# A change to a kernel

A Trainium2 kernel in raw Bass. Each change is traced through the code before it is run; then its result is given, and at the end why.

## The inputs

From the reference program:

~~~python
kernel_name = 'mk_prb_d1_jaxref_r4_0970cb'
_drawn_inputs = setup_inputs
def setup_inputs(seed: int=0):
    np.random.seed(seed)
    _w = jnp.asarray
    def _L0_attn_setup():
        import jax, jax.numpy as jnp
        import numpy as np
        B, L, D = (2, 512, 256)
        H, HD = (16, 64)
        LD = 64
        key = jax.random.key(seed)
        ks = jax.random.split(key, 6)
        s = lambda fan_in: 1.0 / np.sqrt(fan_in)
        x_bld = jax.random.normal(ks[0], (B, L, D), dtype=jnp.float32)
        Wq = jax.random.normal(ks[1], (D, H, HD), dtype=jnp.float32) * s(D)
        Wkv_down = jax.random.normal(ks[2], (D, LD), dtype=jnp.float32) * s(D)
        Wk_up = jax.random.normal(ks[3], (LD, H, HD), dtype=jnp.float32) * s(LD)
        Wv_up = jax.random.normal(ks[4], (LD, H, HD), dtype=jnp.float32) * s(LD)
        Wout = jax.random.normal(ks[5], (H, HD, D), dtype=jnp.float32) * s(H * HD)
        return {'x_bld': x_bld, 'Wq': Wq, 'Wkv_down': Wkv_down, 'Wk_up': Wk_up, 'Wv_up': Wv_up, 'Wout': Wout}
    _L0_attn_in = _L0_attn_setup()
    def _L0_ffn_setup():
        import jax, jax.numpy as jnp
        import numpy as np
        D_MODEL = 256
        key = jax.random.key(seed)
        k_x, k_w, k_a1, k_a2 = jax.random.split(key, 4)
        x = jax.random.normal(k_x, (4, 512, D_MODEL), dtype=jnp.float32)
        weight = jax.random.normal(k_w, (D_MODEL, D_MODEL), dtype=jnp.float32) * 0.02
        aux_weight1 = jax.random.normal(k_a1, (D_MODEL, D_MODEL), dtype=jnp.float32) * 0.02
        aux_weight2 = jax.random.normal(k_a2, (D_MODEL, D_MODEL), dtype=jnp.float32) * 0.02
        bias = jnp.zeros((D_MODEL,), dtype=jnp.float32)
        return {'x': x, 'weight': weight, 'aux_weight1': aux_weight1, 'aux_weight2': aux_weight2, 'bias': bias}
    _L0_ffn_in = _L0_ffn_setup()
    _d = {'L0_attn_x_bld': _L0_attn_in['x_bld'], 'L0_attn_Wq': _L0_attn_in['Wq'], 'L0_attn_Wkv_down': _L0_attn_in['Wkv_down'], 'L0_attn_Wk_up': _L0_attn_in['Wk_up'], 'L0_attn_Wv_up': _L0_attn_in['Wv_up'], 'L0_attn_Wout': _L0_attn_in['Wout'], 'L0_ffn_weight': _L0_ffn_in['weight'], 'L0_ffn_aux_weight1': _L0_ffn_in['aux_weight1'], 'L0_ffn_aux_weight2': _L0_ffn_in['aux_weight2'], 'L0_ffn_bias': _L0_ffn_in['bias']}
    _x0 = _d['L0_attn_x_bld']
    _d['L0_attn_x_bld'] = jax.random.normal(jax.random.fold_in(jax.random.key(seed), 1), (8, 1024, 256), dtype=_x0.dtype)
    del _x0
    return _d
def setup_inputs(seed=0):
    import zlib
    import numpy as np
    out = dict(_drawn_inputs(seed))
    spreads = {'L0_ffn_bias': (0.0, 0.1)}
    factors = {}
    for name, (base, spread) in spreads.items():
        noise = np.random.default_rng([zlib.crc32(name.encode()), seed]).standard_normal(out[name].shape)
        drawn = base * np.exp(spread * noise) if base else spread * noise
        out[name] = jnp.asarray(drawn.astype(out[name].dtype))
    for name, factor in factors.items():
        out[name] = (out[name] * factor).astype(out[name].dtype)
    return out
~~~

## The kernel

This version passes the check below. Parts that the changes do not touch are left out, as marked.

~~~python
import itertools
from contextlib import ExitStack
import concourse.bass as bass
from concourse import mybir
ALU = mybir.AluOpType
ACT = mybir.ActivationFunctionType
# ... lines 7 to 12 stand in the diff
HEADS, HD = 16, 64
OCTET = 8
OCTETS = HEADS // OCTET
PAIRS = OCTET // 2
MAX_BANKS = 3
QUADRANTS, WIDTH, QUARTER = 4, P // 4, 2 * BANK // 4
LOWEST = -3.0e38
EPS = 1e-5
SEGMENT_BLOCKS = [[3, 7, 4, 0], [5, 6, 2, 1]]
PLACE = {0: 0, 3: 1, 4: 2, 7: 3, 1: 0, 2: 1, 5: 2, 6: 3}
BLOCKS = 8
SEGMENTS = 2 * OCTETS
UNITS = 4 * SEGMENTS
# ... lines 26 to 32 stand in the diff
    return 0 if block in SEGMENT_BLOCKS[0] else 1
def octet_of(unit):
    return unit % UNITS // OCTET
def first_step(unit):
    n, r = divmod(unit, UNITS)
    return n * STEPS + sum(block_of(u) + 1 for u in range(r))
def key_block(unit, s):
    return block_of(unit) if s == 0 else s - 1
def max_chunks(unit):
# ... lines 42 to 68 stand in the diff
        self.max_free, self.max_end, self.turned = [], {}, set(range(AHEAD))
        self.y_copied, self.normal, self.xn, self.turned_x = {-1: 0.0}, {}, {}, {}
        self.q_ready = {(0, j): 0.0 for j in range(PAIRS)}
# ... lines 72 to 78 stand in the diff
        self.f = [(b * STEPS + s * SEG_STEPS + 3 * k + 1, (b, i)) for b in range(batches)
                  for s in range(2) for k, i in enumerate(SEGMENT_BLOCKS[s])]
        self.x_at = [(b * STEPS + 2 * SEG_STEPS - 4, b + 1) for b in range(batches - 1)]
    def p0_items(self, b):
        at, out = b * STEPS, []
        for s in range(SEGMENTS):
            seg, more = b * SEGMENTS + s + 1, b + 1 < self.batches
            t = at + s * SEG_STEPS
            if s == SEGMENTS - 1 and more:
                t -= 6
                turns = [("T", (b + 1, c, half)) for half in range(2) for c in range(2)]
                rest = [("K", (b + 1, 0)), ("K", (b + 1, 1)), ("KN", b + 1)]
                out += [(t + 1.2 * n, *item) for n, item in enumerate(turns + rest)]
                t += 9
            if s < SEGMENTS - 1 or more:
                out += [(t + (1.5 if s == SEGMENTS - 1 else 2) * j, "Q", (seg, j)) for j in range(PAIRS)]
        return out
    def run(self, engine, ready, times):
        start = max(self.free[engine], ready)
        self.free[engine] = start + times[0]
# ... lines 99 to 107 stand in the diff
        self.free["PE"] = start + turn + takes
        return start + turn + late
    def after(self, when, kind, key):
        self.later.append((when, kind, key))
        self.later.sort(key=lambda item: item[0])
    def flush(self):
        while self.later and self.later[0][0] <= self.free["PE"] + 100:
            when, kind, key = self.later.pop(0)
            self.plan.append((kind, key))
            if kind in ("QL", "TL", "KL"):
                self.p0_free = self.run("DVE", when, DVE_TIME[kind])
                if kind == "TL":
                    self.turned_x[key] = self.p0_free
            elif kind == "FT":
                self.after(self.run("ACT", when, ACT_TIME[kind]), "FA", key)
            elif kind == "FA":
                self.run("DVE", when, DVE_TIME[kind])
                self.added.add(key)
            elif kind == "X":
                end = self.run("SP", when, (150, LANDING[kind]))
                for k in range(4):
                    self.after(end + 1000 * k, "LN0", (key, k))
            elif kind == "LN0":
                end = self.run("DVE", when, DVE_TIME[kind])
# ... lines 132 to 141 stand in the diff
            elif kind == "LN4":
                self.xn[key] = self.run("DVE", when, DVE_TIME[kind])
            elif kind in ("RG", "RO", "RB"):
                end = self.run("SP", when, (150, LANDING[kind]))
                self.after(end, {"RG": "RC", "RO": "RB", "RB": "NM"}[kind], key)
            elif kind == "RC":
                self.after(self.run("DVE", when, DVE_TIME[kind]), "RO", key)
            elif kind == "NM":
                self.normal[key] = self.run("DVE", when, DVE_TIME[kind])
                self.outs.append((self.n_st / 2, key))
    def choices(self):
# ... lines 153 to 171 left out
        else:
            if self.turns:
                out.append((max(self.max_end[self.turns[0]], self.p1_free), now - 9, self.place_mt))
            if self.outs and self.block_added(self.outs[0][1]):
                at, u = self.outs[0]
# ... lines 177 to 184 left out
        elif self.n_p0 < len(self.p0):
            at, kind, key = self.p0[self.n_p0]
# ... lines 187 to 196 left out
    def p0_ready(self, kind, key):
        if kind == "T":
            b, c, half = key
# ... lines 200 to 207 left out
    def place_st(self, ready):
        t, g = divmod(self.n_st, 2)
        u, s = self.steps[t]
        self.plan.append(("ST", (t, u, s, g)))
        end = self.run("ACT", self.on_pe("ST", ready), ACT_TIME["ST"])
        self.exp.append(end)
        self.masked.append(self.run("POOL", end, (670, 720) if s == 0 else (1320, 1370)))
        self.n_st += 1
        if g == 1 and s == block_of(u):
            self.sums.append((self.masked[-1], u))
    def place_max(self, ready):
        u, h, k0, w = self.maxima[self.n_max]
        self.plan.append(("MAX", self.maxima[self.n_max]))
# ... lines 221 to 227 stand in the diff
        self.n_max += 1
        if last:
            self.max_end[u] = self.max_free[-1]
            self.turns.append(u)
    def place_mt(self, ready):
        u = self.turns.pop(0)
        self.plan.append(("MT", u))
        self.turned.add(u)
        self.p1_free = self.run("ACT", self.on_pe("MT", ready), ACT_TIME["MT"])
        self.rows[u] = self.run("SP", self.p1_free, (150, LANDING["MT"]))
    def place_o(self, ready):
        self.open["P1"] = self.outs.pop(0)[1]
        self.plan.append(("O0", self.open["P1"]))
# ... lines 241 to 247 left out
        key = self.f[self.n_f][1]
# ... lines 249 to 258 left out
    def place_p0(self, ready):
        at, kind, key = self.p0[self.n_p0]
        self.n_p0 += 1
        if kind in ("Q", "K"):
# ... lines 263 to 271 left out
        else:
            self.after(end, "TL", key)
            self.p0_free = 1e12
            b, c, half = key
            if c == 1 and half == 0:
                for k in range(2, 4):
                    self.after(end + 1000 * (k - 2), "LN4", (b, k))
    def place_p0_half(self, ready):
        kind, key = self.open.pop("P0")
        self.plan.append((kind, key))
        end = self.run("ACT", self.on_pe(kind, ready), ACT_TIME[kind])
        self.after(end, kind + "L", key)
        self.p0_free = 1e12
        if kind == "Q":
            self.q_ready[key] = self.run("SP", end, (200, LANDING["Q"]))
    def pv_ready(self, t):
        u, s = self.steps[t]
        if s:
# ... lines 290 to 296 stand in the diff
                break
            if s == block_of(u) and u >= Y_SLOTS and u - Y_SLOTS not in self.normal:
                break
            n, at = n + 1, at + 846
            if s == block_of(u):
                return n, True
        return n, False
    def place_pvs(self, n):
        for t in range(self.n_pv, self.n_pv + n):
            u, s = self.steps[t]
            self.plan.append(("PV", (t, u, s)))
            end = self.on_pe("PV", self.pv_ready(t))
# ... lines 309 to 314 left out
    def sum_ready(self):
        if not self.sums or "P1" in self.open:
            return 1e12
        at, u = self.sums[0]
        return max(at, self.p1_free) if u < Y_SLOTS or u - Y_SLOTS in self.out else 1e12
    def build(self):
        total = len(self.steps)
        while True:
# ... lines 323 to 358 left out
            else:
                pick = min(found, key=lambda c: c[0])
                if self.later and self.later[0][0] < pick[0]:
                    self.free["PE"] = max(self.free["PE"], self.later[0][0] + 1)
                    continue
            pick[2](pick[0])
        return self.plan
def two_parts(kind, key):
    return [(kind + "0", key), (kind, key)]
def body_plan(batches):
# ... lines 369 to 377 stand in the diff
    plan += [("TL", (0, c, half)) for half in range(2) for c in range(2)]
    plan += [("W", "fold wqk 0"), *two_parts("K", (0, 0)), ("KL", (0, 0))]
    plan += [*two_parts("K", (0, 1)), ("KL", (0, 1)), ("W", "fold wqk 1"), ("KN", 0)]
# ... lines 381 to 388 stand in the diff
    def __init__(self, plan):
        self.at = {}
        n = {}
        for kind, key in plan:
            group = "P0" if kind in P0_ITEMS else "P1" if kind in P1_ITEMS else kind
            for name in {group, kind}:
                self.at[name, kind, key] = n.get(name, 0)
                n[name] = n.get(name, 0) + 1
    def has(self, kind, key):
        return (kind, kind, key) in self.at
    def of(self, kind, key):
        return self.at[kind, kind, key]
# ... lines 401 to 404 left out
def build(nc, x, Wq, Wkv_down, Wk_up, Wv_up, Wout, weight, aux1, aux2, bias, out):
    B, L, D = x.shape
# ... lines 407 to 410 left out
    with ctx:
        def sb(name, shape, dt=F32):
            return ctx.enter_context(nc.sbuf_tensor(name, shape, dt))
        names = []
        def sem(name):
            names.append(ctx.enter_context(nc.semaphore(name)))
            return names[-1]
# ... lines 418 to 430 left out
        norm = sb("norm", [P, Y_SLOTS, BANK])
        wqk_hi = sb("wqk_hi", [P, C, HEADS * LATENT], F32R)
        wqk_lo = sb("wqk_lo", [P, C, HEADS * LATENT], F32R)
        wvo = sb("wvo", [P, HEADS // 2, D])
        wff_hi = sb("wff_hi", [P, C, D], F32R)
        wff_lo = sb("wff_lo", [P, C, D], F32R)
        wkv_hi = sb("wkv_hi", [P, C, 2 * LATENT], F32R)
        wkv_lo = sb("wkv_lo", [P, C, 2 * LATENT], F32R)
        bias_all = sb("bias_all", [P, D])
        ident = sb("ident", [P, P])
        ident_f = sb("ident_f", [P, LATENT])
        ident2 = sb("ident2", [P, LATENT], F32R)
        ones = sb("ones", [P, WIDTH])
        causal = sb("causal", [P, BANK])
        maxima = sb("maxima", [P, 4, OCTET, 2])
        joined = sb("joined", [P, 4, OCTET])
        ff = sb("ff", [P, 2, D])
# ... lines 448 to 453 stand in the diff
        ps = ctx.enter_context(nc.psum_tensor("ps", [P, 8, BANK], F32))
        st_bank = [ps[:, i, :] for i in range(ST_BANKS)]
        max_bank = [ps[:, ST_BANKS + i, :] for i in range(MAX_BANKS)]
        y_bank, p1_bank = ps[:, 5, :], ps[:, 7, :]
        wq_banks = [ps[:, n, :] for n in (2, 3, 4, 7)]
        wk_bank = ps[:, 5, :]
        wkv_loaded = sem("wkv_loaded")
        wqk_loaded = sem("wqk_loaded")
        others_loaded = sem("others_loaded")
        consts_made = sem("consts_made")
        w_full = sem("w_full")
        w_copied = sem("w_copied")
# ... lines 466 to 473 stand in the diff
        p0_free = sem("p0_free")
        q_twice = [sem(f"q_twice{j}") for j in range(PAIRS)]
        max_full = sem("max_full")
        max_free = sem("max_free")
        max_joined = sem("max_joined")
        row_ready = sem("row_ready")
        row_placed = [sem(f"row_placed{i}") for i in range(4)]
        st_full = sem("st_full")
        exp_done = sem("exp_done")
        pool_done = sem("pool_done")
        pv_done = sem("pv_done")
        y_copied = sem("y_copied")
        p1_full = sem("p1_full")
        p1_free = sem("p1_free")
        sums_gathered = [sem(f"sums_gathered{i}") for i in range(Y_SLOTS)]
        recip_done = sem("recip_done")
        recips_out = [sem(f"recips_out{i}") for i in range(Y_SLOTS)]
        recips_spread = [sem(f"recips_spread{i}") for i in range(Y_SLOTS)]
        y_normal = sem("y_normal")
        tanh_done = sem("tanh_done")
        ff_added = sem("ff_added")
        stored = [sem(f"stored{s}") for s in range(2)]
# ... lines 496 to 498 left out
        acc_flat = acc[:, :, :].rearrange("p a n -> p (a n)")
# ... lines 500 to 514 left out
        def load_all(sp):
# ... lines 516 to 527 left out
            ):
                sp.dma_start(dst, src).then_inc(signal, 16)
# ... lines 530 to 550 left out
        def fold_on_pe(pe, what, p0_uses):
            def square(bank, left, right):
                for c in range(C):
                    for k in range(C):
                        last = nc.tensor.matmul(ps[:, bank, c * D:(c + 1) * D],
                                                left[:, k, c * P:(c + 1) * P], right[:, k, :],
                                                start=(k == 0), stop=(k == C - 1))
                last.then_inc(w_full, 1)
            def wvo_bank(bank, n):
                for h in range(4 * n, 4 * n + 4):
                    r, at = (h % 2) * HD, (h // 2 % 2) * D
                    last = nc.tensor.matmul(ps[r:r + LATENT, bank, at:at + D],
                                            wvT[r:r + HD, h // 2, :], wout_in[r:r + HD, h // 2, :],
                                            start=True, stop=True)
                last.then_inc(w_full, 1)
            def transposes(dst, pieces):
                for n, piece in enumerate(pieces):
                    rows = piece.shape[0]
                    last = nc.tensor.transpose(dst[:, n * rows:(n + 1) * rows], piece,
                                               ident[0:rows, 0:rows])
                last.then_inc(w_full, 1)
# ... lines 572 to 579 left out
            elif what in ("fold wqk 0", "fold wqk 1"):
                pe.wait_ge(w_copied, 5)
                c = int(what[-1])
                for g in range(2):
                    r = g * HD
                    for j in range(HEADS // 2):
                        last = nc.tensor.matmul(
                            wq_banks[2 * c + g][:, j * LATENT:(j + 1) * LATENT],
                            wqT[r:r + HD, j, c * P:(c + 1) * P], wkT[r:r + HD, j, :],
                            start=True, stop=True)
                    last.then_inc(w_full, 1)
            elif what == "turn others":
                pe.wait_ge(p0_free, p0_uses - 2)
                pe.wait_ge(others_loaded, 96)
                transposes(ps[:, 5, :], [wv_in[:, j * P:(j + 1) * P] for j in range(HEADS // 2)])
# ... lines 595 to 604 stand in the diff
                pe.wait_ge(w_copied, 15)
                square(6, wT, aux12)
                wvo_bank(5, 3)
        def fold_on_act(act, what):
            def copied(n, dst, bank, **scale):
                act.wait_ge(w_full, n)
                nc.scalar.activation(dst, bank, ACT.Copy, **scale).then_inc(w_copied, 1)
            def wvo_part(n):
                return wvo[:, 2 * n:2 * n + 2, :].rearrange("p j d -> p (j d)")
            if what == "turn wq":
                wqT_flat = wqT.rearrange("p j d -> p (j d)")
                for n in range(4):
                    copied(n + 1, wqT_flat[:, n * BANK:(n + 1) * BANK], wq_banks[n])
            elif what == "turn wk":
                copied(5, acc_flat[:, 0:512], wk_bank)
            elif what in ("fold wqk 0", "fold wqk 1"):
                for n in range(2 * int(what[-1]), 2 * int(what[-1]) + 2):
                    copied(6 + n, *wqk_part(wqk_hi, n), scale=HD ** -0.5)
            elif what == "turn others":
# ... lines 624 to 631 stand in the diff
                copied(17, wff_hi[:, :, :].rearrange("p c n -> p (c n)"), ps[:, 6, :])
                copied(18, wvo_part(3), ps[:, 5, :])
        def wqk_part(w, n):
            return (w[:, n // 2, :].rearrange("p (j g n) -> p j g n", g=2, n=LATENT)
                    [:, :, n % 2, :], wq_banks[n].rearrange("p (j n) -> p j n", n=LATENT))
        CONSTANTS = 10
        def fold_on_dve(dve, what):
            both = [slice(r * LATENT, (r + 1) * LATENT) for r in range(2)]
            if what == "casts":
# ... lines 641 to 646 left out
            elif what == "residuals":
# ... lines 648 to 652 left out
                for i in range(2):
                    for half in range(2):
                        nc.vector.tensor_scalar(
                            k_ones[i][LATENT:LATENT + 1, half * BANK:(half + 1) * BANK],
                            causal[64:65, :], 0.0, 1.0, ALU.mult, ALU.add).then_inc(w_split, 1)
            elif what in ("fold wqk 0", "fold wqk 1"):
                for n in range(2 * int(what[-1]), 2 * int(what[-1]) + 2):
                    lo, bank = wqk_part(wqk_lo, n)
                    dve.wait_ge(w_copied, 6 + n)
# ... lines 662 to 665 left out
            elif what == "fold wff":
                dve.wait_ge(w_copied, 17)
# ... lines 668 to 670 left out
        def tensor_program(pe, plan, p0_banks):
            count = Count(plan)
            n_max = n_p0 = n_p1 = 0
            def three_passes(dst, weights, moving, chunks=range(C)):
                for c in chunks:
                    for n, (a, b) in enumerate(((0, 0), (0, 1), (1, 0))):
                        last = nc.tensor.matmul(dst, weights(a, c), moving(b, c),
# ... lines 678 to 686 left out
            for kind, key in plan:
                p0_bank = p0_banks[n_p0 % len(p0_banks)]
                if kind == "ST":
# ... lines 690 to 697 left out
                    if n >= ST_BANKS:
                        pe.wait_ge(exp_done, n - ST_BANKS + 1)
# ... lines 700 to 706 left out
                elif kind == "PV":
                    t, unit, s = key
                    par = unit // UNITS % 2
                    for g in range(2):
# ... lines 711 to 716 left out
                        last = nc.tensor.matmul(y_bank[g * LATENT:(g + 1) * LATENT, :],
                                                latent[par][:, key_block(unit, s), :],
                                                probs[:, t % PT_SLOTS, g * BANK:(g + 1) * BANK],
                                                start=(s == 0), stop=(s == block_of(unit)))
                    last.then_inc(pv_done, 1)
                elif kind == "MAX":
# ... lines 723 to 726 left out
                    if count.has("Q", (seg, h // 2)):
                        n = count.of("Q", (seg, h // 2))
                        pe.wait_ge(q_twice[h // 2], 32 * (n // PAIRS + 1))
                    nc.tensor.matmul(max_bank[n_max % MAX_BANKS][:, 0:w], q_hi[seg % 2][:, h, columns(unit)],
                                     k_hilo[par][:, k0:k0 + w], start=True,
                                     stop=True).then_inc(max_full, 1)
# ... lines 733 to 738 stand in the diff
                        pe.wait_ge(max_joined, count_joined(plan, key))
                    peaks = (maxima[:, key % 4, :, 0] if block_of(key) < 4
                             else joined[:, key % 4, :])
                    nc.tensor.transpose(p1_bank[0:OCTET, 0:P], peaks,
                                        ident[:, :]).then_inc(p1_full, 1)
                    n_p1 += 1
                elif kind == "R":
                    p1_ready()
                    last_step = first_step(key) + block_of(key)
                    pe.wait_ge(pool_done, 2 * last_step + 2)
                    for i in range(QUADRANTS):
# ... lines 750 to 752 left out
                        last = nc.tensor.matmul(p1_bank[i * WIDTH:(i + 1) * WIDTH, 0:QUARTER],
                                                ones[:, :], src, start=True, stop=True)
                    last.then_inc(p1_full, 1)
                    n_p1 += 1
                elif kind in ("O0", "O"):
# ... lines 758 to 760 left out
                    for j in (0, 1) if kind == "O0" else (2, 3):
                        last = nc.tensor.matmul(p1_bank[:, 0:D], norm[:, key % Y_SLOTS, j * P:(j + 1) * P],
                                                wvo[:, octet_of(key) * PAIRS + j, :],
                                                start=(j == 0), stop=(j == PAIRS - 1))
                    if kind == "O":
                        last.then_inc(p1_full, 1)
                        n_p1 += 1
                elif kind == "F":
                    p1_ready()
                    tok = slice(key[1] * P, (key[1] + 1) * P)
                    three_passes(p1_bank[:, 0:D], lambda a, c: (xT_hi, xT_lo)[a][:, c, tok],
                                 lambda b, c: (wff_hi, wff_lo)[b][:, c, :]).then_inc(p1_full, 1)
                    n_p1 += 1
# ... lines 774 to 780 stand in the diff
                                                   ident[:, :])
                    last.then_inc(p0_full, 1)
                    n_p0 += 1
                elif kind in ("K0", "K"):
                    if kind == "K0":
                        if count.has("W", "residuals"):
                            pe.wait_ge(w_split, CONSTANTS)
                        p0_ready()
                        pe.wait_ge(p0_free, count.p0("T", (key[0], 1, 1)) + 1)
                    tok = slice(key[1] * HALF, (key[1] + 1) * HALF)
                    last = three_passes(p0_bank, lambda a, c: (wkv_hi, wkv_lo)[a][:, c, :],
                                        lambda b, c: (xT_hi, xT_lo)[b][:, c, tok],
                                        chunks=[0 if kind == "K0" else 1])
                    if kind == "K":
                        last.then_inc(p0_full, 1)
                        n_p0 += 1
                elif kind == "KN":
                    p0_ready()
                    pe.wait_ge(p0_free, count.p0("K", (key, 1)) + 1)
                    for kb in range(BLOCKS):
                        last = nc.tensor.matmul(p0_bank[:, kb * LATENT:(kb + 1) * LATENT],
                                                k_hilo[key % 2][:, kb * P:(kb + 1) * P],
                                                ident2[:, :], start=True, stop=True)
                    last.then_inc(p0_full, 1)
# ... lines 805 to 807 left out
                elif kind in ("Q0", "Q"):
# ... lines 809 to 813 left out
                    at = (seg % SEGMENTS // 2 * PAIRS + j) * P
                    last = three_passes(p0_bank, lambda a, c: (wqk_hi, wqk_lo)[a][:, c, at:at + P],
                                        lambda b, c: x_blocks((xT_hi, xT_lo)[b], c, seg),
                                        chunks=[0 if kind == "Q0" else 1])
                    if kind == "Q":
                        last.then_inc(p0_full, 1)
# ... lines 820 to 826 left out
        def scalar_program(act, plan, p0_banks):
# ... lines 828 to 831 left out
            for kind, key in plan:
                if kind == "ST":
# ... lines 834 to 836 left out
                    if g == 0 and old >= 0:
# ... lines 838 to 840 left out
                        if diagonal and block_of(old_unit) == 0:
                            act.wait_ge(p1_full, count.p1("R", old_unit) + 1)
# ... lines 843 to 849 left out
                elif kind == "PV" and key[2] == block_of(key[1]):
                    t, unit, s = key
                    act.wait_ge(pv_done, t + 1)
                    if unit >= Y_SLOTS:
                        act.wait_ge(y_normal, unit - Y_SLOTS + 1)
                    nc.scalar.activation(y[:, unit % Y_SLOTS, :], y_bank, ACT.Copy).then_inc(y_copied, 1)
                elif kind == "MT":
# ... lines 857 to 860 left out
                    nc.scalar.activation(neg_rows[:, n % 4, :], p1_bank[0:OCTET, 0:P], ACT.Copy,
                                         scale=-1.0).then_inc(p1_free, 1)
                elif kind == "R":
                    act.wait_ge(p1_full, count.p1(kind, key) + 1)
                    if key >= Y_SLOTS:
                        act.wait_ge(p1_full, count.p1("O", key - Y_SLOTS) + 1)
                    nc.scalar.activation(norm[:, key % Y_SLOTS, 0:QUARTER], p1_bank[:, 0:QUARTER],
                                         ACT.Copy).then_inc(p1_free, 1)
                elif kind == "FT":
                    n = count.of("F", key)
                    act.wait_ge(p1_free, count.p1("F", key) + 1)
                    nc.scalar.activation(ff[:, n % 2, :], ff[:, n % 2, :],
# ... lines 873 to 881 stand in the diff
                    if kind == "T":
                        b, c, half = key
                        nc.scalar.activation(xT_hi[:, c, half * HALF:(half + 1) * HALF], p0_bank,
                                             ACT.Copy).then_inc(p0_hi, 2)
                    elif kind == "K":
                        par, tok = key[0] % 2, slice(key[1] * HALF, (key[1] + 1) * HALF)
                        nc.scalar.activation(k_hilo[par][:, tok], p0_bank,
                                             ACT.Copy).then_inc(p0_hi, 1)
                        nc.scalar.activation(k_ones[par][0:LATENT, tok], p0_bank[0:LATENT, :],
# ... lines 891 to 904 left out
        def vector_program(dve, plan, p0_banks):
            count = Count(plan)
            n_max = n_chain = 0
            def chained(ins):
                nonlocal n_chain
                n_chain += 1
                ins.then_inc(ln_chain, 1)
                dve.wait_ge(ln_chain, n_chain)
            for kind, key in plan:
                if kind == "MAX":
# ... lines 915 to 917 left out
                    if h == 0 and k0 == 0 and count.has("MT", unit - 4):
                        dve.wait_ge(p1_full, count.p1("MT", unit - 4) + 1)
                    if k0 + w == (block_of(unit) + 1) * P:
                        nc.vector.tensor_tensor_reduce(
                            bank, bank, causal[:, BANK - w:BANK], 1.0, LOWEST, ALU.add,
                            ALU.max, maxima[:, unit % 4, h, 0:1]).then_inc(max_free, 1)
                        ends = h == OCTET - 1
                    else:
                        nc.vector.tensor_reduce(maxima[:, unit % 4, h, 1:2], bank, AX.X,
# ... lines 927 to 929 left out
                    if ends and k0 > 0:
                        dve.wait_ge(max_free, n_max)
                        nc.vector.tensor_reduce(joined[:, unit % 4, :], maxima[:, unit % 4, :, :],
                                                AX.X, ALU.max).then_inc(max_joined, 1)
                elif kind == "RC":
                    slot = key % Y_SLOTS
                    dve.wait_ge(sums_gathered[slot], 16 * (key // Y_SLOTS + 1))
                    nc.vector.reciprocal(row_sums[:, slot, :],
# ... lines 938 to 944 stand in the diff
                elif kind == "O":
                    i = block_of(key)
                    dve.wait_ge(p1_full, count.p1(kind, key) + 1)
                    if octet_of(key) == 0:
                        dve.wait_ge(ff_added, count.of("FA", (key // UNITS, i)) + 1)
                    else:
                        dve.wait_ge(p1_free, count.p1("O", key - OCTET) + 1)
                    nc.vector.tensor_tensor(acc[:, i, :], acc[:, i, :], p1_bank[:, 0:D],
                                            ALU.add).then_inc(p1_free, 1)
                elif kind == "F":
                    n = count.of("F", key)
# ... lines 956 to 958 left out
                    nc.vector.tensor_tensor(ff[:, n % 2, :], bias_all[:, :], p1_bank[:, 0:D],
                                            ALU.add).then_inc(p1_free, 1)
                elif kind == "FA":
# ... lines 962 to 964 left out
                    if b > 0:
                        dve.wait_ge(stored[segment_kind(i)], 16 * b * BLOCKS // 2)
                    nc.vector.tensor_tensor(acc[:, i, :], x_in[:, i, :], ff[:, n % 2, :],
                                            ALU.add).then_inc(ff_added, 1)
                elif kind == "W":
                    fold_on_dve(dve, key)
                elif kind == "LN0":
                    b, k = key
                    dve.wait_ge(x_loaded, 16 * (count.of("LN1", b) + 1))
                    for i in (2 * k, 2 * k + 1):
                        last = nc.vector.bn_stats(stats[:, i, :], x_in[:, i, :])
                    chained(last)
                elif kind == "LN1":
# ... lines 978 to 989 stand in the diff
                    chained(nc.vector.tensor_scalar(ln[:, 3, :], ln[:, 4, :], -0.5, 1.5, ALU.mult,
                                                    ALU.add))
                    chained(nc.vector.tensor_tensor(ln[:, 1, :], ln[:, 2, :], ln[:, 3, :],
                                                    ALU.mult))
                elif kind == "LN4":
                    b, k = key
                    if k >= 2:
                        dve.wait_ge(p0_full, count.p0("T", (b, 1, 0)) + 1)
                    elif b > 1:
                        dve.wait_ge(p0_full, count.p0("T", (b - 1, 1, 1)) + 1)
                    for i in (2 * k, 2 * k + 1):
                        last = nc.vector.tensor_scalar(xn[:, i % 4, :], x_in[:, i, :],
                                                       mean_var[:, i, 0:1], ln[:, 1, i:i + 1],
                                                       ALU.subtract, ALU.mult)
                    last.then_inc(xn_ready, 1)
                elif kind in ("TL", "KL", "QL"):
# ... lines 1006 to 1008 left out
                    if kind == "TL":
                        b, c, half = key
# ... lines 1011 to 1019 left out
                    elif kind == "QL":
                        seg, j = key
                        for g in range(2):
                            rows = slice(g * LATENT, (g + 1) * LATENT)
                            last = nc.vector.tensor_tensor(
                                q_lo[seg % 2][0:LATENT, 2 * j + g, :], p0_bank[rows, :],
                                q_hi[seg % 2][rows, 2 * j + g, :].bitcast(F32), ALU.subtract)
                        last.then_inc(p0_free, 1)
        def gpsimd_program(pool, plan):
            count = Count(plan)
            for kind, key in plan:
# ... lines 1031 to 1033 left out
                slot = t % PT_SLOTS
# ... lines 1035 to 1043 left out
                if s == 1:
                    if g == 0 and unit >= SUM_SLOTS:
                        pool.wait_ge(p1_full, count.p1("R", unit - SUM_SLOTS) + 1)
# ... lines 1047 to 1050 left out
                nc.gpsimd.tensor_tensor(sums, other, probs[:, slot, part],
                                        ALU.add).then_inc(pool_done, 1)
        def sync_program(sp, plan):
            count = Count(plan)
            for kind, key in plan:
                if kind == "Q":
                    seg, j = key
                    sp.wait_ge(p0_hi, 2 * count.p0(kind, key) + 2)
# ... lines 1059 to 1064 left out
                elif kind == "MT":
                    n = count.of(kind, key)
                    sp.wait_ge(p1_free, count.p1(kind, key) + 1)
                    row = q_lo[key // 4 % 2][LATENT:LATENT + 1, :, columns(key)]
                    sp.dma_start(row.bitcast(F32),
                                 neg_rows[:, n % 4, :].bitcast(F32)).then_inc(row_placed[n % 4], 16)
                elif kind == "RG":
                    slot = key % Y_SLOTS
                    sp.wait_ge(p1_free, count.p1("R", key) + 1)
                    sp.dma_start(row_sums[:, slot, :], norm[0:P:WIDTH, slot, 0:QUARTER]
                                 ).then_inc(sums_gathered[slot], 16)
                elif kind == "RO":
                    slot = key % Y_SLOTS
                    sp.wait_ge(recip_done, count.of("RC", key) + 1)
                    sp.dma_start(recips[slot], row_sums[:, slot, :]).then_inc(recips_out[slot], 16)
# ... lines 1080 to 1088 stand in the diff
                    sp.dma_start(out[key // UNITS, i * P:(i + 1) * P, :],
                                 acc[:, i, :]).then_inc(stored[segment_kind(i)], 16)
                elif kind == "X":
                    sp.wait_ge(ff_added, BLOCKS * key)
                    sp.dma_start(x_in[:, :, :], x[key].rearrange("(i p) d -> p i d", p=P)
                                 ).then_inc(x_loaded, 16)
            for j in range(PAIRS):
                sp.wait_ge(q_twice[j], 32 * sum(k == "Q" and key[1] == j for k, key in plan))
            turned = sum(k == "MT" for k, _ in plan)
            for i in range(min(4, turned)):
                sp.wait_ge(row_placed[i], 16 * ((turned - i + 3) // 4))
            outputs = sum(k == "O" and octet_of(u) == 1 for k, u in plan)
            if outputs:
                for s in range(2):
                    sp.wait_ge(stored[s], 16 * outputs // 2)
        def run(plan, p0_banks, load=None, make_constants=None):
            with nc.Block() as block:
                @block.tensor
                def _(pe):
                    tensor_program(pe, plan, p0_banks)
                @block.scalar
                def _(act):
                    scalar_program(act, plan, p0_banks)
                @block.vector
                def _(dve):
                    vector_program(dve, plan, p0_banks)
                @block.gpsimd
                def _(pool):
                    if make_constants:
                        make_constants(pool)
                    gpsimd_program(pool, plan)
                @block.sync
                def _(sp):
                    if load:
                        load(sp)
                    sync_program(sp, plan)
            nc.all_engine_barrier(sems_to_clear=range(names[0].num, names[-1].num + 1))
# ... lines 1126 to 1144 left out
~~~

## The check

Each version is built for the chip and then run in the instruction-level simulator with its race detector on. The run must end, and the outputs must be finite and agree with the reference within bounds. A version can fail by a data race, a semaphore race, a deadlock, NaN or inf, wrong values, a read of memory that it has not written, or a refusal by the build. The simulator fills memory that was never written with NaN and refuses most reads of bytes that still belong to an earlier tile. The race detector takes semaphore waits and drains, with what follows from them, as order. Queue order serves between TensorE's matmuls and transposes, except in the row-tile case below; on another engine it does not order a compute instruction's write after an earlier compute instruction's read, whatever the distance. It also counts as data races, when nothing orders them, two engines on one PSUM bank and 32-partition quadrant, reads included; two matmuls from different row tiles of one tiling mode into one bank and quadrant; and two Pool instructions in which different Q7 cores both read or both write the same 16 partitions, the cores being counted from each operand's start partition. A wait on an engine's compute instruction covers its earlier compute instructions. Most reads of SBUF or PSUM bytes last written under another tensor's name are refused, padding included.

## Change 1, to the kernel above

~~~diff
--- before.py
+++ after.py
@@ -7,6 +7,7 @@
 AX = mybir.AxisListType
 F32 = mybir.dt.float32
 F32R = mybir.dt.float32r
+I32 = mybir.dt.int32
 P = 128
 BANK = 512
 LATENT = 64
@@ -26,7 +27,7 @@
 STEPS = OCTETS * BLOCKS * (BLOCKS + 1) // 2
 SEG_STEPS = STEPS // SEGMENTS
 AHEAD = 1
-ST_BANKS, PT_SLOTS, Y_SLOTS, SUM_SLOTS = 2, 6, 3, 3
+ST_BANKS, PT_SLOTS, Y_SLOTS, SUM_SLOTS = 2, 7, 3, 2
 def block_of(unit):
     return SEGMENT_BLOCKS[unit // 4 % 2][unit % 4]
 def segment_kind(block):
@@ -42,27 +43,28 @@
     keys = (block_of(unit) + 1) * P
     cuts = [(0, min(keys, BANK))] + ([(BANK, keys - BANK)] if keys > BANK else [])
     return [(unit, h, k0, w) for h in range(OCTET) for k0, w in cuts]
-PE_TIME = {"ST": (462, 665), "PV": (846, 1070), "R": (510, 730), "MT": (60, 330), "O0": (864, 1100),
+PE_TIME = {"ST": (462, 665), "PV": (846, 1070), "R": (462, 680), "MT": (60, 330), "O0": (864, 1100),
            "O": (864, 1100), "F": (708, 920), "T": (440, 660), "K0": (693, 900), "K": (693, 900),
            "KN": (900, 1100), "Q0": (693, 900), "Q": (693, 900)}
 ACT_TIME = {"ST": (510, 650), "PV": (510, 650), "MT": (255, 310), "R": (330, 450),
-            "FT": (420, 470), "LN2": (4000, 1800), "T": (510, 650), "K": (1180, 1300),
+            "FT": (420, 470), "T": (510, 650), "K": (1180, 1300),
             "KN": (510, 650), "Q": (1230, 1300)}
-DVE_TIME = {"QL": (1300, 1400), "TL": (620, 720), "KL": (670, 770), "O": (350, 480),
-            "F": (340, 450), "FA": (700, 950), "RC": (850, 1000), "NM": (750, 900),
-            "LN0": (800, 900), "LN1": (1500, 1600), "LN3": (2000, 2200), "LN4": (700, 1300)}
+DVE_TIME = {"QL": (1300, 1400), "TL": (620, 720), "KL": (670, 770), "O": (390, 520),
+            "F": (390, 520), "FA": (700, 950), "RC": (970, 1050), "NM": (750, 900),
+            "LN0": (800, 900), "LN1": (2000, 2200), "LN4": (700, 1300)}
 LANDING = {"Q": 2900, "MT": 2300, "X": 6000, "RG": 2600, "RO": 2200, "RB": 4300}
-NARROW = ("PV", "R")
-INTO_NARROW, OUT_OF_NARROW = 145, 205
-BATCH = 3
+WIDTHS = {"PV": 64, "R": 32}
+INTO_PAIRS, INTO_QUADS, OUT_OF_TILES = 155, 100, 205
+BATCH = 4
 SOON = 60
+LEAD = 12
 class Order:
     def __init__(self, batches):
         self.batches, self.units = batches, batches * UNITS
         self.steps = [(u, s) for u in range(self.units) for s in range(block_of(u) + 1)]
         self.plan, self.later = [], []
         self.free = dict.fromkeys(("PE", "ACT", "DVE", "POOL", "SP"), 0.0)
-        self.narrow = False
+        self.width = P
         self.n_st = self.n_pv = self.n_max = self.n_p0 = self.n_f = 0
         self.exp, self.masked, self.pv = [], [], []
         self.rows = {u: 0.0 for u in range(AHEAD)}
@@ -72,7 +74,8 @@
         self.p0_free = self.p1_free = 0.0
         self.open = {}
         self.maxima = [c for u in range(AHEAD, self.units) for c in max_chunks(u)]
-        self.max_at = list(itertools.accumulate([c[3] / (OCTET * P) for c in self.maxima], initial=0))
+        self.max_at = list(itertools.accumulate([c[3] / (OCTET * P) for c in self.maxima],
+                                                initial=sum(block_of(u) + 1 for u in range(AHEAD)) - LEAD))
         self.turns, self.sums, self.outs = [], [], []
         self.summed, self.out, self.added, self.kn = set(), set(), set(), {0}
         self.p0 = [item for b in range(batches) for item in self.p0_items(b)]
@@ -99,9 +102,9 @@
         return start + times[1]
     def on_pe(self, kind, ready, times=None):
         takes, late = times or PE_TIME[kind]
-        narrow = kind in NARROW
-        turn = (INTO_NARROW if narrow else OUT_OF_NARROW) if narrow != self.narrow else 0
-        self.narrow = narrow
+        width = WIDTHS.get(kind, P)
+        turn = {P: OUT_OF_TILES, 64: INTO_PAIRS, 32: INTO_QUADS}[width] if width != self.width else 0
+        self.width = width
         start = max(self.free["PE"], ready)
         if ready > self.free["PE"]:
             start += 90
@@ -132,10 +135,6 @@
                 if key[1] == 3:
                     self.after(end, "LN1", key[0])
             elif kind == "LN1":
-                self.after(self.run("DVE", when, DVE_TIME[kind]), "LN2", key)
-            elif kind == "LN2":
-                self.after(self.run("ACT", when, ACT_TIME[kind]), "LN3", key)
-            elif kind == "LN3":
                 end = self.run("DVE", when, DVE_TIME[kind])
                 for k in range(2):
                     self.after(end + 1000 * k, "LN4", (key, k))
@@ -221,7 +220,7 @@
         slot = max(0.42 * w + 16, 112)
         end = self.on_pe("MAX", ready, (slot, 0.84 * w + 0))
         whole = k0 + w == (block_of(u) + 1) * P
-        dve = (w + 80) / 0.96 if whole else 605
+        dve = (w + 100) / 0.96 if whole else 610
         last = h == OCTET - 1 and whole
         dve += 200 if last and k0 else 0
         self.max_free.append(self.run("DVE", end, (dve, dve + (180 if whole else 130))))
@@ -290,7 +289,7 @@
             return max(self.exp[2 * t: 2 * t + 2])
         return max(*self.masked[2 * t: 2 * t + 2], self.y_copied.get(u - 1, 1e12))
     def pv_batch(self):
-        n, at = 0, self.free["PE"] + INTO_NARROW
+        n, at = 0, self.free["PE"] + INTO_PAIRS
         for t in range(self.n_pv, self.n_st // 2):
             u, s = self.steps[t]
             if self.pv_ready(t) > at + SOON:
@@ -369,9 +368,9 @@
     return Order(batches).build()
 def first_plan():
     plan = [("LN0", (0, k)) for k in range(4)]
-    plan += [("LN1", 0), ("LN2", 0), ("W", "casts"), ("LN3", 0)]
+    plan += [("LN1", 0)]
     plan += [("LN4", (0, k)) for k in range(2)]
-    plan += [("W", "turn wq"), ("W", "residuals"), ("T", (0, 0, 0)), ("T", (0, 1, 0)),
+    plan += [("W", "turn wq"), ("W", "casts"), ("W", "residuals"), ("T", (0, 0, 0)), ("T", (0, 1, 0)),
              ("W", "turn wk")]
     plan += [("LN4", (0, k)) for k in range(2, 4)]
     plan += [("T", (0, c, 1)) for c in range(2)]
@@ -381,8 +380,9 @@
     for j in range(PAIRS):
         plan += two_parts("Q", (0, j)) + [("QL", (0, j - 1))] * (j > 0)
     maxima = [("MAX", c) for u in range(AHEAD) for c in max_chunks(u)]
-    return (plan + [("W", "turn others")] + maxima[:2] + [("QL", (0, PAIRS - 1))] + maxima[2:]
-            + [("W", "fold wvo"), ("W", "fold wff")] + [("MT", u) for u in range(AHEAD)])
+    plan += maxima[:2] + [("QL", (0, PAIRS - 1)), maxima[2], ("W", "turn others")] + maxima[3:5]
+    plan += [("W", "fold aux")] + maxima[5:7] + [("W", "fold wvo"), maxima[7]]
+    return plan + [("MT", 0), ("W", "fold wff")]
 P0_ITEMS = ("T", "K", "KN", "Q")
 P1_ITEMS = ("MT", "R", "O", "F")
 class Count:
@@ -448,6 +448,7 @@
         stats = sb("stats", [P, BLOCKS, 6])
         mean_var = sb("mean_var", [P, BLOCKS, 2])
         ln = sb("ln", [P, 5, BLOCKS])
+        bits = sb("bits", [P, 2, BLOCKS], I32)
         rows = sb("rows", [32 + OCTET, 4, P], F32R)
         neg_rows, row_sums = rows[0:OCTET, :, :], rows[32:32 + OCTET, 0:Y_SLOTS, :].bitcast(F32)
         recips = nc.dram_tensor("recips", [Y_SLOTS, OCTET, P], F32, kind="Internal").ap()
@@ -466,8 +467,6 @@
         w_split = sem("w_split")
         x_loaded = sem("x_loaded")
         ln_chain = sem("ln_chain")
-        var_ready = sem("var_ready")
-        sqrt_done = sem("sqrt_done")
         xn_ready = sem("xn_ready")
         p0_full = sem("p0_full")
         p0_hi = sem("p0_hi")
@@ -595,10 +594,11 @@
                 for bank, w in ((7, aux1_in), (1, w_in)):
                     transposes(ps[:, bank, :], [w[:, c, k * P:(k + 1) * P]
                                                 for k in range(C) for c in range(C)])
-            elif what == "fold wvo":
+            elif what == "fold aux":
                 pe.wait_ge(w_copied, 12)
                 pe.wait_ge(p0_free, p0_uses - 1)
                 square(6, aux1T, aux2_in)
+            elif what == "fold wvo":
                 for n, bank in enumerate((5, 7, 1)):
                     wvo_bank(bank, n)
             elif what == "fold wff":
@@ -624,8 +624,9 @@
                 copied(10, acc_flat[:, 512:1024], ps[:, 5, :])
                 copied(11, norm[:, 0, :], ps[:, 7, :])
                 copied(12, acc_flat[:, 1536:2048], ps[:, 1, :])
+            elif what == "fold aux":
+                copied(13, acc_flat[:, 1024:1536], ps[:, 6, :])
             elif what == "fold wvo":
-                copied(13, acc_flat[:, 1024:1536], ps[:, 6, :])
                 for n, bank in enumerate((5, 7, 1)):
                     copied(14 + n, wvo_part(n), ps[:, bank, :])
             elif what == "fold wff":
@@ -733,6 +734,8 @@
                     n_max += 1
                 elif kind == "MT":
                     p1_ready()
+                    if count.has("W", "fold wvo"):
+                        pe.wait_ge(w_copied, 15)
                     if block_of(key) < 4:
                         pe.wait_ge(max_free, n_max_of[key])
                     else:
@@ -774,7 +777,7 @@
                 elif kind == "T":
                     p0_ready()
                     b, c, half = key
-                    pe.wait_ge(xn_ready, 4 * count.of("LN3", b) + 2 * half + 2)
+                    pe.wait_ge(xn_ready, 4 * count.of("LN1", b) + 2 * half + 2)
                     for k in range(4):
                         last = nc.tensor.transpose(p0_bank[:, k * P:(k + 1) * P],
                                                    xn[:, k, c * P:(c + 1) * P],
@@ -873,9 +876,6 @@
                                          ACT.Tanh).then_inc(tanh_done, 1)
                 elif kind == "W":
                     fold_on_act(act, key)
-                elif kind == "LN2":
-                    act.wait_ge(var_ready, count.of("LN1", key) + 1)
-                    nc.scalar.activation(ln[:, 1, :], ln[:, 0, :], ACT.Sqrt).then_inc(sqrt_done, 1)
                 elif kind in P0_ITEMS:
                     act.wait_ge(p0_full, count.p0(kind, key) + 1)
                     p0_bank = p0_banks[count.p0(kind, key) % len(p0_banks)]
@@ -938,7 +938,7 @@
                                          row_sums[:, slot, :]).then_inc(recip_done, 1)
                 elif kind == "NM":
                     slot = key % Y_SLOTS
-                    dve.wait_ge(recips_spread[slot], 16 * (key // Y_SLOTS + 1))
+                    dve.wait_ge(recips_spread[slot], 32 * (key // Y_SLOTS + 1))
                     dve.wait_ge(y_copied, key + 1)
                     nc.vector.tensor_tensor(norm[:, slot, :], y[:, slot, :], norm[:, slot, :],
                                             ALU.mult).then_inc(y_normal, 1)
@@ -978,12 +978,13 @@
                     for i in range(BLOCKS):
                         last = nc.vector.bn_aggr(mean_var[:, i, :], stats[:, i, :])
                     chained(last)
-                    nc.vector.tensor_scalar(ln[:, 0, :], mean_var[:, :, 1], EPS, None,
-                                            ALU.add).then_inc(var_ready, 1)
-                elif kind == "LN3":
-                    dve.wait_ge(sqrt_done, count.of("LN2", key) + 1)
-                    chained(nc.vector.reciprocal(ln[:, 2, :], ln[:, 1, :]))
-                    chained(nc.vector.tensor_tensor(ln[:, 3, :], ln[:, 2, :], ln[:, 2, :],
+                    chained(nc.vector.tensor_scalar(ln[:, 0, :], mean_var[:, :, 1], EPS, None,
+                                                    ALU.add))
+                    chained(nc.vector.tensor_scalar(bits[:, 0, :], ln[:, 0, :].bitcast(I32), 1, None,
+                                                    ALU.logical_shift_right))
+                    chained(nc.vector.tensor_scalar(bits[:, 1, :], bits[:, 0, :], -1.0, float(0x5f3759df),
+                                                    ALU.mult, ALU.add))
+                    chained(nc.vector.tensor_tensor(ln[:, 3, :], bits[:, 1, :].bitcast(F32), bits[:, 1, :].bitcast(F32),
                                                     ALU.mult))
                     chained(nc.vector.tensor_tensor(ln[:, 4, :], ln[:, 3, :], ln[:, 0, :],
                                                     ALU.mult))
@@ -1080,9 +1081,11 @@
                 elif kind == "RB":
                     slot = key % Y_SLOTS
                     sp.wait_ge(recips_out[slot], 16 * (key // Y_SLOTS + 1))
-                    two = recips[slot].rearrange("(g j) q -> g (j q)", g=2)
-                    sp.dma_start(norm[:, slot, :], two.unsqueeze(1).broadcast_to([2, LATENT, BANK])
-                                 ).then_inc(recips_spread[slot], 16)
+                    for g in range(2):
+                        row = recips[slot:slot + 1, g * PAIRS:(g + 1) * PAIRS, :]
+                        sp.dma_start(norm[g * LATENT:(g + 1) * LATENT, slot, :],
+                                     row.rearrange("a j q -> a (j q)").broadcast_to([LATENT, BANK])
+                                     ).then_inc(recips_spread[slot], 16)
                 elif kind == "O" and octet_of(key) == 1:
                     i = block_of(key)
                     sp.wait_ge(p1_free, count.p1(kind, key) + 1)
~~~

### Trace

1. The hunks in order.
 - `I32` is added. `PT_SLOTS` goes 6 to 7, `SUM_SLOTS` 3 to 2.
 - Timing tables, `WIDTHS`, `LEAD`, `BATCH`, `on_pe` and `pv_batch` change the static order. The "LN2" and "LN3" kinds leave `flush`.
 - `first_plan`: LN2 and LN3 go, "casts" moves behind "turn wq", "fold aux" is new, and MAX items interleave with the W items. "fold wff" comes after MT 0.
 - `bits` [P, 2, 8] int32 is new. `var_ready` and `sqrt_done` go.
 - PE and ACT: `square(6, aux1T, aux2_in)` and copy 13 move to "fold aux". MT waits for `w_copied` 15. T counts LN1 instead of LN3. The ACT Sqrt is gone.
 - DVE: NM waits for 32 per use. LN1 starts its reciprocal root from an integer trick. The reciprocal of LN3 is gone.
 - SP: RB becomes two DMAs.

2. Slots. `probs` is indexed by `t % PT_SLOTS` and grows by one slot, 2*512*4 = 4096 bytes per partition if a slot holds the two 512-wide parts that PV reads. The declaration is left out and the total cannot be formed. For the sums, unit u at `s == 1` waits `count.p1("R", unit - SUM_SLOTS) + 1`, so unit 2 waits for R of unit 0. Could that close a cycle? R of unit 0 needs `pool_done` of unit 0's last step only, and the order is planned as one list. The guard for this constant inside `choices` or `build` is left out, so this rests open but without a printed fault.

3. Fold order on PE against ACT. Increments of `w_full`: after "turn others" the count is 12, since `copied(12, ...)` is the last there. "fold aux" makes 13, "fold wvo" 14, 15, 16, "fold wff" 17 and 18. ACT copies with waits 13, then 14 to 16, then 17 and 18: these match. Bank 5 was read by copy 10, 7 by 11, 1 by 12; "fold aux" waits for `w_copied` 12 and its PE wait precedes the `wvo_bank` matmuls. Bank 6 is rewritten in "fold wff" after `pe.wait_ge(w_copied, 15)`, past copy 13. `aux12` from `acc_flat[:, 1024:1536]` is also copy 13. Closed.

4. MT 0 now lies before "fold wff" and writes bank 7. Bank 7's last user is `wvo_bank(7, 1)`, whose copy is 14 + 1 = 15. The new `pe.wait_ge(w_copied, 15)` covers it exactly. ACT issues the fold wvo copies before its MT work, so that wait can be met. MT's other wait is for unit 0's maxima, which DVE reaches before "fold wff". No cycle.
 MAX banks are `ps[:, 2..4]`; the interleaved folds use 5, 6, 7 and 1. Unit 0 has block 3, so 512 keys, one chunk per head, 8 chunks: `maxima[:2]`, `[2]`, `[3:5]`, `[5:7]`, `[7]` are all eight. Closed.

5. RB. `recips[slot:slot + 1, g*4:(g+1)*4, :]` is [1, 4, 128], rearranged to [1, 512] and broadcast to [64, 512]. For g = 0 the destination is partitions 0 to 63, for g = 1 64 to 127, disjoint. Two completions of 16 make 32 per use; NM for key 0 waits 32, for key 3 waits 64. Could a later round's increments fill the count? Key 3's RB follows R of key 3, whose ACT copy waits for O of key 0, and O consumes the product that NM of key 0 made. Only full counts are waited for, as the Trainium skill's "DMA: Bandwidth & Descriptors" requires. Closed.

6. T's wait: `4 * count.of("LN1", b) + 2 * half + 2`. For batch 0, LN1 has ordinal 0, so half 0 waits 2 and half 1 waits 4. LN4 for k = 0..3 increments `xn_ready` once each. Right. The removed semaphores are used by LN1, LN2 and LN3 only in printed lines, and all of those uses go. "casts" behind "turn wq" touches DVE only; its body is left out.

7. LN1, op by op, with the tail that the diff leaves alone:
 - `ln[:, 0]` = var + EPS.
 - `bits[:, 0]` = `ln[:, 0]` as int32 shifted right by 1. Its read is ordered by `chained`.
 - `bits[:, 1]` = `bits[:, 0] * -1.0 + 0x5f3759df`. VectorE computes in fp32 and is exact only below 2^24, by the page "VectorE: DVE Perf Modes". For a variance near 1 the bits are 0x3f800000, half is 0x1fc00000, about 5.3e8, and the result is about 1.06e9, below 2^31. Rounding to a few tens of units in a mantissa of 2^23 is about 1e-5 relative, harmless for a starting guess.
 - `ln[:, 3]` = guess squared, from `bits[:, 1]` as F32.
 - `ln[:, 4]` = `ln[:, 3] * ln[:, 0]`.
 - `ln[:, 3]` = `ln[:, 4] * -0.5 + 1.5`.
 - `tensor_tensor(ln[:, 1, :], ln[:, 2, :], ln[:, 3, :], ALU.mult)`.

8. Who writes `ln[:, 2, :]`? Before the change it was `nc.vector.reciprocal(ln[:, 2, :], ln[:, 1, :])` in LN3. That line is among the removed ones. The new lines put the guess in `bits[:, 1, :]` and none of them writes plane 2. The context after the hunk starts at the line that forms `ln[:, 4, :]`, and the two lines behind it are untouched. LN0 writes `stats`, LN4 only reads `ln[:, 1, i:i + 1]`. `ln` is [P, 5, 8] and `bits` is a separate tensor, so no aliasing supplies the bytes. No printed line of the changed program writes plane 2.

9. First trip. `first_plan` runs LN0 four times, then LN1 for batch 0, so this product is the last op of the first normalization. It reads 8 never-written fp32 values per partition on all 128 partitions. Filled memory there is NaN, and `ln[:, 1, :]`, then all of `xn`, `xT_hi` and everything behind it rest on this product. No wait or branch avoids it, and it lies ahead of every T, K, Q and MAX.

10. A second matter on the same lines: with only one Newton step the guess's error of about 3e-2 would shrink to about 2e-3 relative. Whether the bounds admit that is moot, because the step multiplies by plane 2 and not by the guess.

11. Weighing. The fold order, MT's new wait and RB's doubled count hold in the printed lines; the sums slots and SBUF space rest on left-out lines. The certain fault, on every schedule, is the read of `ln[:, 2, :]` that lost its writer. It is met in LN1 of the first plan, before any output. The forecast is a read of never-written memory.

Verdict before the run: it reads memory that it has not written, or goes out of bounds (chance of passing: 3 in 100).

### Result

The version read memory that it had not written, or went out of bounds.

~~~text
RuntimeError: Attempt to read data for sbuf tensor ln (id: 43) accessed memory that's uninitialized
~~~

## Trying a fix

Step 8 found it: the uninitialized tensor `ln` in the message is plane `ln[:, 2, :]`, whose reciprocal writer was removed. The repair must multiply by the guess in `bits[:, 1, :]`; storing that product in plane 2 and repeating the Newton step also answers step 10.

~~~diff
--- before.py
+++ after.py
@@ -991,4 +991,12 @@
                     chained(nc.vector.tensor_scalar(ln[:, 3, :], ln[:, 4, :], -0.5, 1.5, ALU.mult,
                                                     ALU.add))
+                    chained(nc.vector.tensor_tensor(ln[:, 2, :], bits[:, 1, :].bitcast(F32), ln[:, 3, :],
+                                                    ALU.mult))
+                    chained(nc.vector.tensor_tensor(ln[:, 3, :], ln[:, 2, :], ln[:, 2, :],
+                                                    ALU.mult))
+                    chained(nc.vector.tensor_tensor(ln[:, 4, :], ln[:, 3, :], ln[:, 0, :],
+                                                    ALU.mult))
+                    chained(nc.vector.tensor_scalar(ln[:, 3, :], ln[:, 4, :], -0.5, 1.5, ALU.mult,
+                                                    ALU.add))
                     chained(nc.vector.tensor_tensor(ln[:, 1, :], ln[:, 2, :], ln[:, 3, :],
                                                     ALU.mult))
~~~

Plane 2 is now written before its reads, and `chained` orders every reuse of planes 3 and 4. The guess's error of 3.4e-2 falls to about 1.7e-3 after one step and 5e-6 after two. No tensor grows, and `n_chain` counts the four added operations. The first stop hid the rest of the run, so the two sum slots and the new fold order remain a risk, though their printed waits hold. Chance of passing: 86 in 100.

The patched version passed the check.

The pass confirms that giving plane 2 a writer cures the fault and that the fold order, the two sum slots and the SBUF total hold in this check; the patched version was not run on a chip. No wait was loosened and nothing of the change is undone; the patch adds four operations to each LN1. Whether a single Newton step would stay within the bounds was not run, so the need for the second step is not proven.

## Why change 1 failed

The deciding rule is the check's: a version can fail by a read of memory that it has not written. Before the change, LN3 protected the closing product, because `nc.vector.reciprocal(ln[:, 2, :], ln[:, 1, :])` filled its first operand. The `chained` waits order the instructions but supply no data.

A chip would be harmed too: whatever SBUF held in plane 2 would scale every normalized row. That follows from the code; not run on a chip.

The trace in hindsight. The forecast was right, and by the real cause. Step 8 decided it by asking who writes `ln[:, 2, :]`; step 9 placed the read in the first LN1. Step 2 rested on left-out lines for the sums slots and the space. Its "only" is too strong: before its `pool_done` wait the branch for R also calls `p1_ready()`, so R has a second wait to meet. The patched version leaves those, the fold order, the wait for `w_copied` 15 and the two RB transfers as the change made them, so its pass settles those doubts for the simulator. Step 10's second concern, a single Newton step with about 2e-3 relative error, does not arise in the patched version, which makes two.

To carry over. When a change replaces the start of a computation and keeps its tail, list every buffer plane the tail reads and find the writer of each in the new code. A removed instruction may have been the only writer of an operand in an unchanged line just outside the diff.
